# A change to a kernel

A Trainium2 kernel in raw Bass. Each change is traced through the code before it is run; then its result is given, and at the end why.

## The inputs

From the reference program:

~~~python
kernel_name = 'mk_recurrent_d2_jaxref_r8_415e50'
~~~

The reference program's inputs, by name, type and shape:

~~~text
L0_attn_x: float32 [8, 512, 128]
L0_attn_Wg: float32 [128, 128]
L0_attn_bg: float32 [128]
L0_attn_Wv: float32 [128, 128]
L0_attn_bv: float32 [128]
L0_attn_Wd: float32 [128, 128]
L0_attn_bd: float32 [128]
L0_ffn_macro_w: float32 [128, 4]
L0_ffn_micro_w: float32 [4, 128, 2]
L0_ffn_gate_w: float32 [8, 128, 256]
L0_ffn_up_w: float32 [8, 128, 256]
L0_ffn_down_w: float32 [8, 256, 128]
L1_attn_Wq: float32 [128, 128]
L1_attn_bq: float32 [128]
L1_attn_Wk: float32 [128, 128]
L1_attn_bk: float32 [128]
L1_attn_Wv: float32 [128, 128]
L1_attn_bv: float32 [128]
L1_attn_Wo: float32 [128, 128]
L1_attn_bo: float32 [128]
L1_ffn_gate_w: float32 [8, 128]
L1_ffn_w1: float32 [8, 128, 128]
L1_ffn_w2: float32 [8, 128, 128]
L1_ffn_w3: float32 [8, 128, 128]
L1_ffn_w1s: float32 [1, 128, 128]
L1_ffn_w2s: float32 [1, 128, 128]
L1_ffn_w3s: float32 [1, 128, 128]
~~~

## The kernel

This version passes the check below. Parts that the changes do not touch are left out, as marked.

~~~python
from contextlib import ExitStack
import concourse.bass as bass
from concourse import mybir
ALU = mybir.AluOpType
ACT = mybir.ActivationFunctionType
AX_X = mybir.AxisListType.X
F32 = mybir.dt.float32
I32 = mybir.dt.int32
U32 = mybir.dt.uint32
P = 128
SEQS = 8
TPS = 4
SEQ = TPS * P
TILES = SEQS * TPS
HALVES = 2
HT = TILES // HALVES
HSEQ = SEQS // HALVES
GROUPS = 4
EPG = 2
F0 = 256
FT = HT + GROUPS - 1
SORTED = HALVES * FT
ROW = P + EPG
HC = EPG * F0 // P
E1 = 8
PAIRS = E1 // 2
UNITS = PAIRS + 1
USEQ = UNITS * TPS
GU0 = EPG * F0
W0 = 2 * GU0 + HC * P
NR = GROUPS + GROUPS * EPG
RING = 3
BANKS = (0, 1, 7)
SCORE_BANKS = (6, 4, 5, 6)
EXP_AT = 13
DVE_TURNS = (12, 13)
LN_EPS = 1e-5
TOPK_EPS = 1e-9
ATT_EPS = 1e-6
MAGIC = float(1 << 23)
C_ID, C_LOWER, C_CAUSAL, C_ONES = (i * P for i in range(4))
C_FALL = C_CAUSAL + SEQ
C_TILE = C_FALL + E1
CONSTS = C_TILE + FT
# ... lines 45 to 47 left out
):
    ctx = ExitStack()
    with ctx:
        def sb(name, shape, dt=F32):
            return ctx.enter_context(nc.sbuf_tensor(name, shape, dt))
        def sem(name):
            return ctx.enter_context(nc.semaphore(name))
        sorted_rows = nc.dram_tensor("sorted_rows", [SORTED * P, ROW], F32, kind="Internal").ap()
        sorted_y = nc.dram_tensor("sorted_y", [SORTED * P, P], F32, kind="Internal").ap()
# ... lines 57 to 60 left out
        ps = ctx.enter_context(nc.psum_tensor("ps", [P, 8, 512], F32))
        cst = sb("cst", [P, CONSTS])
        ident = cst[:, C_ID:C_ID + P]
        lower = cst[:, C_LOWER:C_LOWER + P]
        ones = cst[:, C_ONES:C_ONES + P]
        fall = cst[:, C_FALL:C_FALL + E1]
        r0 = sb("r0", [P, NR])
# ... lines 68 to 81 left out
        minus_half = sb("minus_half", [P, 2 * TPS])
        minus_one = sb("minus_one", [P, 1])
        zero_rows = sb("zero_rows", [P, 2 * ROW])
        warm = sb("warm", [P, 1])
        xa = sb("xa", [P, TILES, P])
        xnT = sb("xnT", [P, SEQS * SEQ])
        sorted_sb = sb("sorted_sb", [P, FT + TILES, ROW])
        rows = sorted_sb[:, FT:FT + TILES, :]
        slot = sb("slot", [P, TILES], U32)
        group = sb("group", [1, SORTED], I32)
        sT = sb("sT", [P, TILES, P])
        ya = xnT[:, :].rearrange("p (t d) -> p t d", d=P)
        st = sb("st", [P, HT, 6])
        mv = sb("mv", [P, HT, 2])
        var = sb("var", [P, HT])
        rstd = sb("rstd", [P, HT])
        xnb = sb("xnb", [P, HT, P])
        lgT = sb("lgT", [NR, 2, SEQ])
        th_r = sb("th_r", [P, HT, NR])
        sc_r = sb("sc_r", [P, HT, NR])
        best = sb("best", [P, HT])
        best_e = sb("best_e", [P, HT])
        mfac = sb("mfac", [P, HT])
        ohg = sb("ohg", [P, HT, GROUPS])
        cum = sb("cum", [P, GROUPS, HT])
        cnt = sb("cnt", [P, GROUPS])
        tot = sb("tot", [P, 2 * GROUPS])
        ntile = sb("ntile", [P, GROUPS])
        ends = sb("ends", [P, GROUPS])
# ... lines 111 to 128 left out
        gy = sb("gy", [P, SEQ])
        st1 = sb("st1", [P, TPS, 6])
        mv1 = sb("mv1", [P, TPS, 2])
        var1 = sb("var1", [P, TPS])
        rstd1 = sb("rstd1", [P, TPS])
        xn1 = sb("xn1", [P, TPS, P])
        xn1T = sb("xn1T", [P, SEQ])
        xc = sb("xc", [P, TPS, P])
        expq, linq = tg, tv
        qT = sb("qT", [P, SEQ])
        kT = sb("kT", [P, SEQ])
        vo = sb("vo", [P, TPS, P + 1])
        at = xnb[:, :, :].rearrange("p (s t) d -> p s (t d)", s=TPS)
        lg = sb("lg", [P, TPS, E1])
        e1 = sb("e1", [P, TPS, E1])
        pr = sb("pr", [P, TPS, E1])
        rq = sb("rq", [P, TPS, E1])
        oh1 = sb("oh1", [P, TPS, E1])
        oh2 = sb("oh2", [P, TPS, E1])
        rm = sb("rm", [P, TPS])
        rs = sb("rs", [P, TPS])
        score = sb("score", [P, TPS, E1])
        den = sb("den", [P, TPS])
        s1 = sb("s1", [P, TPS, P])
        sg1 = sb("sg1", [P, RING, 2 * P])
# ... lines 154 to 158 left out
        names = """dummy_set warm x_in consts_in attn0_in attn1_in experts0_in experts1_in zeroed zero_tile pool_const
            chain vars rstds normed turned xnT_ready routed lgT_ready lg_turned scored rows_ready
            counted placed slots_ready group_ready bias0_ready bias1_ready
            rec_mm rec_act rec_x rec_scan rec_turned rec_out fused fused_out
            f_row f_turned f_w f_xT f_gate f_up f_sg f_h f_hT f_hTs f_down f_y gathered
            c_chain c_gy c_var c_rstd c_xn c_turned c_xT c_copy c_q c_k c_lin c_expq c_qkT
# ... lines 165 to 170 left out
        def wait(eng, name, value):
            if not (isinstance(value, int) and value <= 0):
                eng.wait_ge(s[name] if isinstance(name, str) else name, value)
        FREE = 16
        scattered = [sem(f"scattered{h}") for h in range(HALVES)]
        def tile_of(tiles, n):
            return tiles[bass.ds(n, 1)].rearrange("o p c -> (o p) c")
        def seq_of(tiles, q):
            return tiles[:, bass.ds(q * TPS, TPS), :]
        def tile_at(tiles, n):
            return tiles[:, bass.ds(n, 1), :].rearrange("p o c -> p (o c)")
        def before_in_ring(j, u):
            if u >= RING:
                return USEQ * j + u - RING + 1
            if isinstance(j, int) and j == 0:
                return 0
            return USEQ * (j - 1) + max(v for v in range(USEQ) if v % RING == u) + 1
        block = ctx.enter_context(nc.Block())
        @block.sync
        def _(sp):
            for q in range(HSEQ):
                sp.dma_start(xa[:, TPS * q:TPS * (q + 1), :], x_t[q]).then_inc(s["x_in"], 16)
            sp.dma_start(cst[:, :], consts).then_inc(s["consts_in"], 16)
            sp.dma_start(r0[:, :], router0).then_inc(s["consts_in"], 16)
            sp.wait_ge(s["x_in"], 16 * HSEQ)
            for q in range(HSEQ, SEQS):
                sp.dma_start(xa[:, TPS * q:TPS * (q + 1), :], x_t[q]).then_inc(s["x_in"], 16)
            sp.dma_start(a0w[:, :], attn0_w).then_inc(s["attn0_in"], 16)
            sp.dma_start(a0b[:, :], attn0_b).then_inc(s["attn0_in"], 16)
            sp.wait_ge(s["zero_tile"], 1)
            sp.dma_start(sorted_rows.rearrange("(p n r) c -> p n (r c)", p=P, r=2),
                         zero_rows[:, :].unsqueeze(1).broadcast_to([P, SORTED // 2, 2 * ROW])).then_inc(s["zeroed"], 16)
            for to, src in ((a1w, attn1_w), (a1b, attn1_b), (wo, wo1), (bo, bo1)):
                sp.dma_start(to[:, :], src).then_inc(s["attn1_in"], 16)
            sp.dma_start(w0s[:, :], experts0).then_inc(s["experts0_in"], 16)
            sp.dma_start(vg_w[:, P:P + E1], w13[:, (2 * E1 + 2) * P:]).then_inc(s["experts1_in"], 16)
            sp.dma_start(w13s[:, :], w13[:, 0:(2 * E1 + 2) * P]).then_inc(s["experts1_in"], 16)
            sp.dma_start(w2s[:, :], w2).then_inc(s["experts1_in"], 16)
            for h in range(HALVES):
                sp.wait_ge(scattered[h], 16 * HT)
                n = slice(FT * h, FT * (h + 1))
                sp.dma_start(sorted_sb[:, n, :], rows_t[:, n, :]).then_inc(sorted_in[h], 16)
            for h in range(HALVES):
                sp.wait_ge(s["f_y"], FT * (h + 1))
                n = slice(FT * h, FT * (h + 1))
                sp.dma_start(y_t[:, n, :], sorted_sb[:, n, 0:P]).then_inc(y_stored[h], 16)
            with sp.Fori(0, SEQS) as b:
                for t in range(TPS):
                    sp.wait_ge(s["m_xo"], b * TPS + t + 1)
                    sp.dma_start(tile_of(out_t, b * TPS + t), xo[:, t % 2, :]).then_inc(o_stored[t % 2], 16)
            for par in range(2):
                sp.wait_ge(o_stored[par], FREE + 16 * TILES // 2)
            for h in range(HALVES):
                sp.wait_ge(y_stored[h], 16)
        @block.gpsimd
        def _(pool):
            pool.memset(minus_half[:, :], -0.5).then_inc(s["pool_const"], 1)
            pool.memset(zero_rows[:, :], 0.0).then_inc(s["zero_tile"], 1)
            pool.memset(vo[:, :, P:P + 1], 1.0).then_inc(s["pool_const"], 1)
            pool.memset(minus_one[:, :], -1.0).then_inc(s["pool_const"], 1)
            pool.wait_ge(s["pool_const"], 3)
            for i in range(2 * HALVES):
                pool.wait_ge(s["vars"], i + 1)
                if i >= 2:
                    pool.wait_ge(s["normed"], 2 * (i - 1))
                part = slice((i % 2) * 2 * TPS, (i % 2 + 1) * 2 * TPS)
                pool.tensor_tensor(rstd[:, part], var[:, part], minus_half[:, :], ALU.pow).then_inc(s["rstds"], 1)
            pool.wait_ge(s["zeroed"], 16)
            for h in range(HALVES):
                pool.wait_ge(s["slots_ready"], h + 1)
                pool.wait_ge(s["rows_ready"], HSEQ * (h + 1))
                for t in range(HT * h, HT * (h + 1)):
                    pool.indirect_dma_start(
                        sorted_rows, bass.IndirectOffsetOnAxis(ap=slot[:, t:t + 1], axis=0),
                        rows[:, t, :], None).then_inc(scattered[h], 16)
            def gather(b):
                if b % HSEQ == 0:
                    pool.wait_ge(y_stored[b // HSEQ], 16)
                if b > 0:
                    pool.wait_ge(s["gathered"], 16 * TPS * b)
                for t in range(TPS * b, TPS * (b + 1)):
                    pool.indirect_dma_start(
                        ya[:, t, :], None, sorted_y[0:FT * P * (b // HSEQ + 1)],
                        bass.IndirectOffsetOnAxis(ap=slot[:, t:t + 1], axis=0)).then_inc(s["gathered"], 16)
            def row_at_hand(n, par):
                wait(pool, "f_turned", n - 1)
                wait(pool, "f_w", n - 1)
                pool.tensor_copy(srow[:, par, :], tile_at(sorted_sb, n)).then_inc(s["f_row"], 1)
            def rows_at_hand(i):
                for par in range(2):
                    row_at_hand(2 * i + par, par)
            mid = FT // 2
            pool.wait_ge(sorted_in[0], 16)
            rows_at_hand(0)
            with pool.Fori(1, mid) as i:
                rows_at_hand(i)
            pool.wait_ge(sorted_in[1], 16)
            late = SORTED // 2 - HSEQ
            with pool.Fori(mid, late) as i:
                rows_at_hand(i)
            for b in range(HSEQ):
                rows_at_hand(late + b)
                gather(b)
            gather(HSEQ)
            for b in range(SEQS):
                pool.wait_ge(s["c_var"], b + 1)
                pool.tensor_tensor(rstd1[:, :], var1[:, :], minus_half[:, 0:TPS], ALU.pow).then_inc(s["c_rstd"], 1)
                if HSEQ + 1 + b < SEQS:
                    gather(HSEQ + 1 + b)
                pool.wait_ge(s["c_xT"], b + 1)
                for t in range(TPS):
                    if b > 0:
                        pool.wait_ge(s["m_gu"], USEQ * (b - 1) + UNITS * (t + 1))
                    pool.tensor_copy(xc[:, t, :], xn1T[:, t * P:(t + 1) * P]).then_inc(s["c_copy"], 1)
        @block.scalar
        def _(act):
            act.wait_ge(s["dummy_set"], 1)
            nc.scalar.activation(dummy[:, 1:2], dummy[:, 0:1], ACT.Silu).then_inc(s["warm"], 1)
            def xnT_out(h, j):
                act.wait_ge(s["turned"], HSEQ * h + j + 1)
                q = HSEQ * h + j
                nc.scalar.copy(xnT[:, q * SEQ:(q + 1) * SEQ], ps[:, j, :]).then_inc(s["xnT_ready"], 1)
            def lgT_out(h, j):
                act.wait_ge(s["routed"], HSEQ * h + j + 1)
                if HSEQ * h + j >= 2:
                    act.wait_ge(s["lg_turned"], HSEQ * h + j - 1)
                nc.scalar.copy(lgT[:, j % 2, :], ps[0:NR, 4 + j % 2, :]).then_inc(s["lgT_ready"], 1)
            for h in range(HALVES):
                xnT_out(h, 0)
                xnT_out(h, 1)
                lgT_out(h, 0)
                lgT_out(h, 1)
                xnT_out(h, 2)
                xnT_out(h, 3)
                lgT_out(h, 2)
                lgT_out(h, 3)
                act.wait_ge(s["lg_turned"], HSEQ * (h + 1))
                nc.scalar.activation(th_r[:, :, :], ps[:, 6, 0:HT * NR].rearrange("p (t r) -> p t r", r=NR),
                                     ACT.Tanh, scale=0.5).then_inc(s["scored"], 1)
                for j in range(HSEQ):
                    t = HT * h + TPS * j
                    nc.scalar.copy(rows[:, t:t + TPS, 0:P], xnb[:, TPS * j:TPS * (j + 1), :]).then_inc(s["rows_ready"], 1)
            act.wait_ge(s["bias0_ready"], 1)
            def rec_tanh(q, par):
                act.wait_ge(s["rec_mm"], q + 1)
                wait(act, "rec_scan", q - 1)
                nc.scalar.activation(tg[:, par, :], ps[:, 3 * par, :], ACT.Tanh, bias=a0bh[:, 0:1], scale=0.5)
                nc.scalar.activation(tv[:, par, :], ps[:, 3 * par + 1, :], ACT.Tanh, bias=a0b[:, 1:2])
                nc.scalar.activation(td[:, par, :], ps[:, 3 * par + 2, :], ACT.Tanh, bias=a0bh[:, 2:3],
                                     scale=0.5).then_inc(s["rec_act"], 1)
            def rec_out(q, par):
                act.wait_ge(s["rec_turned"], q + 1)
                nc.scalar.copy(seq_of(sT, q), ps[:, 6 + par, :].rearrange("p (t d) -> p t d", d=P)).then_inc(s["rec_out"], 1)
            def rec_pair(i):
                rec_tanh(2 * i, 0)
                if not (isinstance(i, int) and i == 0):
                    rec_out(2 * i - 1, 1)
                rec_tanh(2 * i + 1, 1)
                rec_out(2 * i, 0)
            rec_pair(0)
            with act.Fori(1, SEQS // 2) as i:
                rec_pair(i)
            rec_out(SEQS - 1, 1)
            def sxT_out(n, par):
                act.wait_ge(s["f_turned"], n + 1)
                nc.scalar.copy(sxT[:, par, :], ps[:, 7, 0:P]).then_inc(s["f_xT"], 1)
            def gate_silu(n, par):
                act.wait_ge(s["f_gate"], n + 1)
                wait(act, "f_h", n - 1)
                nc.scalar.activation(sg0[:, par, :], ps[:, par, :], ACT.Silu).then_inc(s["f_sg"], 1)
            def h0T_out(n, par):
                act.wait_ge(s["f_hT"], n + 1)
                nc.scalar.copy(h0T[:, par, :], ps[:, 4 + par, :]).then_inc(s["f_hTs"], 1)
            def experts0_slot(n, par, before=1, after=1):
                gate_silu(n, par)
                if after:
                    sxT_out(n + 1, 1 - par)
                if before:
                    h0T_out(n - 1, 1 - par)
# ... lines 350 to 358 left out
            def front(k, u):
# ... lines 360 to 363 left out
                if u == 8:
                    act.wait_ge(s["c_turned"], k + 1)
                    wait(act, "c_copy", TPS * k)
                    nc.scalar.copy(xn1T[:, :], ps[:, 4, :]).then_inc(s["c_xT"], 1)
                for at_u, i, name in ((9, 0, "c_q"), (10, 1, "c_k")):
                    if u == at_u:
# ... lines 370 to 394 left out
            def unit_hT(j, u):
                n = USEQ * j + u
                w = 2 * P if u % UNITS < PAIRS else P
                act.wait_ge(s["m_hT"], n + 1)
                if u - 1 in DVE_TURNS:
                    act.wait_ge(s["m_hTs"], n)
                nc.scalar.copy(h1T[:, u % 2, 0:w], ps[:, 2, 0:w]).then_inc(s["m_hTs"], 1)
            def final_silu(j, t):
                act.wait_ge(s["m_y"], USEQ * j + UNITS * (t + 1))
                if t >= 2:
                    act.wait_ge(s["m_of"], TPS * j + t - 1)
                else:
                    wait(act, "m_of", TPS * j + t - 1)
                nc.scalar.activation(gf[:, t % 2, :], ps[:, 3, 0:P], ACT.Silu).then_inc(s["m_gf"], 1)
            def step(k, fronts=True, tiles=True, before=True):
                for u in range(USEQ):
                    if tiles:
                        unit_silu(k - 1, u)
                        if (before or u >= 2) and u - 2 not in DVE_TURNS:
                            unit_hT(k - 1, u - 2)
                        if (u - 2) % UNITS == 0 and (before or u > 2):
                            final_silu(k - 1, (u - 2) // UNITS - 1)
                    if fronts:
                        front(k, u)
            act.wait_ge(s["bias1_ready"], 1)
            act.wait_ge(s["pool_const"], 3)
            step(0, tiles=False)
            step(1, before=False)
            with act.Fori(2, SEQS) as k:
                step(k)
            step(SEQS, fronts=False)
            unit_hT(SEQS - 1, USEQ - 2)
            unit_hT(SEQS - 1, USEQ - 1)
            final_silu(SEQS - 1, TPS - 1)
        @block.tensor
        def _(pe):
            pe.wait_ge(s["consts_in"], 32)
            def turn_xn(h, j):
                pe.wait_ge(s["normed"], HSEQ * h + j + 1)
                for t in range(TPS):
                    last = pe.transpose(ps[:, j, t * P:(t + 1) * P], xnb[:, TPS * j + t, :], ident)
                last.then_inc(s["turned"], 1)
            def route(h, j):
                q = HSEQ * h + j
                pe.wait_ge(s["xnT_ready"], q + 1)
                if q >= 2:
                    pe.wait_ge(s["lgT_ready"], q - 1)
                pe.matmul(ps[0:NR, 4 + j % 2, :], r0[:, :], xnT[:, q * SEQ:(q + 1) * SEQ],
                          start=True, stop=True).then_inc(s["routed"], 1)
            def turn_logits(h, j):
                pe.wait_ge(s["lgT_ready"], HSEQ * h + j + 1)
                if h > 0 and j == 0:
                    pe.wait_ge(s["scored"], h)
                for t in range(TPS):
                    c = (TPS * j + t) * NR
                    last = pe.transpose(ps[:, 6, c:c + NR], lgT[:, j % 2, t * P:(t + 1) * P], ident[0:NR, 0:NR])
                last.then_inc(s["lg_turned"], 1)
            for h in range(HALVES):
                turn_xn(h, 0)
                turn_xn(h, 1)
                route(h, 0)
                route(h, 1)
                turn_xn(h, 2)
                turn_xn(h, 3)
                turn_logits(h, 0)
                turn_logits(h, 1)
                route(h, 2)
                route(h, 3)
                turn_logits(h, 2)
                turn_logits(h, 3)
                pe.wait_ge(s["counted"], h + 1)
                pe.matmul(ps[:, 7, 0:GROUPS], lower, cum[:, :, HT - 1], start=True, stop=True)
                pe.matmul(ps[:, 7, GROUPS:2 * GROUPS], ones, cum[:, :, HT - 1], start=True, stop=True).then_inc(s["placed"], 1)
            pe.wait_ge(s["attn0_in"], 32)
            def rec_project(q, par):
                wait(pe, "rec_act", q - 1)
                for i in range(3):
                    last = pe.matmul(ps[:, 3 * par + i, :], a0w[:, i * P:(i + 1) * P],
                                     xnT[:, bass.ds(q * SEQ, SEQ)], start=True, stop=True)
                last.then_inc(s["rec_mm"], 1)
            def rec_turn(q, par):
                pe.wait_ge(s["rec_scan"], q + 1)
                for t in range(TPS):
                    last = pe.transpose(ps[:, 6 + par, t * P:(t + 1) * P], scan[:, par, t * P:(t + 1) * P], ident)
                last.then_inc(s["rec_turned"], 1)
            def rec_pair(i):
                rec_project(2 * i, 0)
                if not (isinstance(i, int) and i == 0):
                    rec_turn(2 * i - 1, 1)
                rec_project(2 * i + 1, 1)
                rec_turn(2 * i, 0)
            rec_pair(0)
            with pe.Fori(1, SEQS // 2) as i:
                rec_pair(i)
            rec_turn(SEQS - 1, 1)
            pe.wait_ge(s["rec_out"], SEQS)
            pe.wait_ge(s["attn1_in"], 16 * 4)
            pe.wait_ge(s["bias1_ready"], 1)
            pe.matmul(ps[:, 6, 0:P], a1w[:, 2 * P:3 * P], wo[:, :], start=True, stop=True)
            pe.matmul(ps[:, 6, P:2 * P], bv_cols[:, :], wo[:, :], start=True, stop=True).then_inc(s["fused"], 1)
            pe.wait_ge(s["experts0_in"], 16)
            pe.wait_ge(s["group_ready"], HALVES)
            at_hand = [pe.alloc_register(f"at_hand{par}") for par in range(2)]
            behind = [pe.alloc_register(f"behind{par}") for par in range(2)]
            def group_of(reg):
                return pe.snap(reg, min_val=0, max_val=(GROUPS - 1) * W0)
            def turn_rows(n, par):
                pe.wait_ge(s["f_row"], n + 1)
                pe.transpose(ps[:, 7, 0:P], srow[:, par, 0:P], ident).then_inc(s["f_turned"], 1)
            def gate(n, par):
                g = group_of(at_hand[par])
                pe.wait_ge(s["f_xT"], n + 1)
                pe.matmul(ps[:, par, :], sxT[:, par, :], w0s[:, bass.ds(g, GU0)],
                          start=True, stop=True).then_inc(s["f_gate"], 1)
            def up(n, par):
                g = group_of(at_hand[par])
                pe.matmul(ps[:, 2 + par, :], sxT[:, par, :], w0s[:, bass.ds(g + GU0, GU0)],
                          start=True, stop=True).then_inc(s["f_up"], 1)
            def turn_h0(n, par):
                pe.wait_ge(s["f_h"], n + 1)
                for c in range(HC):
                    last = pe.transpose(ps[:, 4 + par, c * P:(c + 1) * P], h0[:, par, c * P:(c + 1) * P], ident)
                last.then_inc(s["f_hT"], 1)
            def down(n, par):
                g = group_of(behind[par])
                pe.wait_ge(s["f_hTs"], n + 1)
                wait(pe, "f_y", n)
                for c in range(HC):
                    last = pe.matmul(ps[:, 6, 0:P], h0T[:, par, c * P:(c + 1) * P],
                                     w0s[:, bass.ds(g + 2 * GU0 + c * P, P)], start=(c == 0), stop=(c == HC - 1))
                last.then_inc(s["f_down"], 1)
            def experts0_slot(n, par, before=2, after=1):
                gate(n, par)
                if before > 1:
                    down(n - 2, par)
                pe.reg_mov(behind[par], at_hand[par])
                if after:
                    turn_rows(n + 1, 1 - par)
                up(n, par)
                if after:
                    pe.reg_load(at_hand[1 - par], group[0:1, bass.ds(n + 1, 1)])
                if before > 0:
                    turn_h0(n - 1, 1 - par)
# ... lines 538 to 552 left out
            def front(k, u):
                if u == 8:
                    pe.wait_ge(s["c_xn"], k + 1)
                    for t in range(TPS):
                        last = pe.transpose(ps[:, 4, t * P:(t + 1) * P], xn1[:, t, :], ident)
                    last.then_inc(s["c_turned"], 1)
                if u == 9:
                    pe.wait_ge(s["c_xT"], k + 1)
                    wait(pe, "c_s1", k)
                    pe.matmul(ps[:, 5, :], a1w[:, 0:P], xn1T[:, :], start=True, stop=True).then_inc(s["c_q"], 1)
                if u == 10:
                    pe.matmul(ps[:, 6, :], a1w[:, P:2 * P], xn1T[:, :], start=True, stop=True).then_inc(s["c_k"], 1)
                for at_u, bank, pair in ((11, 4, 0), (12, 5, 1)):
                    if u == at_u:
                        if pair:
                            pe.wait_ge(s["c_lin"], 2 * k + 1)
                        for t in (2 * pair, 2 * pair + 1):
                            o = (t % 2) * (P + E1)
                            last = pe.matmul(ps[:, bank, o:o + P + E1], xn1T[:, t * P:(t + 1) * P], vg_w[:, :],
                                             start=True, stop=True)
                        last.then_inc(s["c_v"], 1)
            def scores(k, sr):
                if sr == 0:
                    pe.wait_ge(s["c_qkT"], 2 * (k + 1))
                    pe.wait_ge(s["c_lg"], 2 * (k + 1))
                if sr == 3:
                    pe.wait_ge(s["c_at"], TPS * k + 1)
                pe.matmul(ps[:, SCORE_BANKS[sr], 0:SEQ - sr * P], kT[:, sr * P:(sr + 1) * P], qT[:, sr * P:SEQ],
                          start=True, stop=True).then_inc(s["c_a"], 1)
            def attend(j):
                pe.wait_ge(s["c_at"], TPS * (j + 1))
                for c in range(TPS):
                    o = (c % 2) * (P + 1)
                    for sr in range(c + 1):
                        last = pe.matmul(ps[:, 5 + c // 2, o:o + P + 1], at[:, sr, c * P:(c + 1) * P], vo[:, sr, :],
                                         start=(sr == 0), stop=(sr == c))
                last.then_inc(s["c_num"], 1)
            def unit_gu(j, u):
                t, p = divmod(u, UNITS)
                w = 4 * P if p < PAIRS else 2 * P
                if p == 0:
                    pe.wait_ge(s["c_copy"], TPS * j + t + 1)
                wait(pe, "m_h", before_in_ring(j, u))
                pe.matmul(ps[:, BANKS[u % RING], 0:w], xc[:, t, :], w13s[:, 4 * P * p:4 * P * p + w],
                          start=True, stop=True).then_inc(s["m_gu"], 1)
            def unit_turn(j, u):
                n = USEQ * j + u
                pe.wait_ge(s["m_h"], n + 1)
                wait(pe, "m_hTs", n)
                for e in range(2 if u % UNITS < PAIRS else 1):
                    last = pe.transpose(ps[:, 2, e * P:(e + 1) * P], h1[:, u % USEQ % RING, e * P:(e + 1) * P], ident)
                last.then_inc(s["m_hT"], 1)
            def unit_down(j, u):
                t, p = divmod(u, UNITS)
                n = USEQ * j + u
                pe.wait_ge(s["m_hTs"], n + 1)
                if p == 0:
                    pe.wait_ge(s["m_gf"], FREE + TPS * j + t)
                for e in range(2 if p < PAIRS else 1):
                    last = pe.matmul(ps[:, 3, 0:P], h1T[:, u % 2, e * P:(e + 1) * P],
                                     w2s[:, (2 * p + e) * P:(2 * p + e + 1) * P],
                                     start=(p == 0 and e == 0), stop=(p == PAIRS))
                last.then_inc(s["m_y"], 1)
            def step(k, fronts=True, tiles=True, before=True):
                for u in range(USEQ):
                    if tiles:
# ... lines 619 to 627 left out
                    if fronts:
                        front(k, u)
            step(0, tiles=False)
            step(1, before=False)
            with pe.Fori(2, SEQS) as k:
                step(k)
            step(SEQS, fronts=False)
            unit_turn(SEQS - 1, USEQ - 2)
            unit_down(SEQS - 1, USEQ - 3)
            unit_turn(SEQS - 1, USEQ - 1)
            unit_down(SEQS - 1, USEQ - 2)
            unit_down(SEQS - 1, USEQ - 1)
        @block.vector
        def _(dve):
            chain = [0]
            def link(ins):
                chain[0] += 1
                ins.then_inc(s["chain"], 1)
                dve.wait_ge(s["chain"], chain[0])
            nc.vector.memset(dummy[:, :], 0.0).then_inc(s["dummy_set"], 1)
            dve.sem_inc(s["m_gf"], FREE)
            for par in range(2):
                dve.sem_inc(o_stored[par], FREE)
            def stats(h):
                dve.wait_ge(s["x_in"], 16 * HSEQ * (h + 1))
                for i in range(2):
                    r = range(2 * TPS * i, 2 * TPS * (i + 1))
                    for t in r:
                        last = nc.vector.bn_stats(st[:, t, :], xa[:, HT * h + t, :])
                    link(last)
                    for t in r:
                        last = nc.vector.bn_aggr(mv[:, t, :], st[:, t, :])
                    link(last)
                    nc.vector.tensor_scalar(var[:, r.start:r.stop], mv[:, r.start:r.stop, 1], LN_EPS, None,
                                            ALU.add).then_inc(s["vars"], 1)
            def normalise(h):
                if h > 0:
                    dve.wait_ge(s["turned"], HSEQ * h)
                    dve.wait_ge(s["rows_ready"], HSEQ * h)
                for j in range(HSEQ):
                    if j % 2 == 0:
                        dve.wait_ge(s["rstds"], 2 * h + j // 2 + 1)
                    for t in range(TPS * j, TPS * (j + 1)):
                        last = nc.vector.tensor_scalar(xnb[:, t, :], xa[:, HT * h + t, :], mv[:, t, 0:1], rstd[:, t:t + 1],
                                                       ALU.subtract, ALU.mult)
                    last.then_inc(s["normed"], 1)
            def slots(h):
                dve.wait_ge(s["scored"], h + 1)
                link(nc.vector.tensor_scalar(sc_r[:, :, :], th_r[:, :, :], 0.5, 0.5, ALU.mult, ALU.add))
                macro = sc_r[:, :, 0:GROUPS]
                micro = sc_r[:, :, GROUPS:NR].rearrange("p t (g e) -> p t g e", e=EPG)
                to_groups = [P, HT, GROUPS]
                link(nc.vector.tensor_reduce(best[:, :], macro, AX_X, ALU.max))
                link(nc.vector.tensor_tensor(ohg[:, :, :], macro, best[:, :].unsqueeze(2).broadcast_to(to_groups), ALU.is_ge))
                link(nc.vector.tensor_tensor(ohg[:, :, :], ohg[:, :, :],
                                             fall[:, E1 - GROUPS:E1].unsqueeze(1).broadcast_to(to_groups), ALU.mult))
                link(nc.vector.tensor_reduce(best_e[:, :], ohg[:, :, :], AX_X, ALU.max))
                link(nc.vector.tensor_tensor(ohg[:, :, :], ohg[:, :, :],
                                             best_e[:, :].unsqueeze(2).broadcast_to(to_groups), ALU.is_equal))
                if h > 0:
                    dve.wait_ge(s["placed"], h)
                for g in range(GROUPS):
                    last = nc.vector.tensor_tensor_scan(cum[:, g, :], ones[:, 0:HT], ohg[:, :, g], 0.0, ALU.mult, ALU.add)
                last.then_inc(s["counted"], 1)
                link(nc.vector.tensor_tensor(usum[:, :, :], micro[:, :, :, 0], micro[:, :, :, 1], ALU.add))
                link(nc.vector.tensor_scalar(usum[:, :, :], usum[:, :, :], TOPK_EPS, None, ALU.add))
                link(nc.vector.reciprocal(usum[:, :, :], usum[:, :, :]))
                link(nc.vector.tensor_scalar(mfac[:, :], best[:, :], TOPK_EPS, None, ALU.add))
                link(nc.vector.reciprocal(mfac[:, :], mfac[:, :]))
                link(nc.vector.tensor_tensor(mfac[:, :], mfac[:, :], best[:, :], ALU.mult))
                link(nc.vector.tensor_tensor(usum[:, :, :], usum[:, :, :],
                                             mfac[:, :].unsqueeze(2).broadcast_to(to_groups), ALU.mult))
                link(nc.vector.tensor_tensor(usum[:, :, :], usum[:, :, :], ohg[:, :, :], ALU.mult))
                link(nc.vector.tensor_tensor(uw[:, :, :, :], micro,
                                             usum[:, :, :].unsqueeze(3).broadcast_to([P, HT, GROUPS, EPG]), ALU.mult))
                nc.vector.tensor_reduce(rows[:, HT * h:HT * (h + 1), P:ROW], uw[:, :, :, :].rearrange("p t g e -> p t e g"),
                                        AX_X, ALU.add)
                dve.wait_ge(s["placed"], h + 1)
                link(nc.vector.tensor_copy(tot[:, :], ps[:, 7, 0:2 * GROUPS]))
                link(nc.vector.tensor_scalar(ntile[:, :], tot[:, GROUPS:2 * GROUPS], 1.0 / P, (P / 2 - 0.5) / P,
                                             ALU.mult, ALU.add))
                link(nc.vector.tensor_scalar(ntile[:, :], ntile[:, :], MAGIC, MAGIC, ALU.add, ALU.subtract))
                link(nc.vector.tensor_tensor_scan(ends[:, :], ones[:, 0:GROUPS], ntile[:, :], 0.0, ALU.mult, ALU.add))
                link(nc.vector.tensor_tensor(base[:, :], ends[:, :], ntile[:, :], ALU.subtract))
                link(nc.vector.scalar_tensor_tensor(base[:, :], base[:, :], float(P), tot[:, 0:GROUPS], ALU.mult, ALU.add))
                link(nc.vector.tensor_scalar(base[:, :], base[:, :], float(h * FT * P - 1), None, ALU.add))
                link(nc.vector.tensor_tensor(where[:, :, :], cum[:, :, :],
                                             base[:, :].unsqueeze(2).broadcast_to([P, GROUPS, HT]), ALU.add))
                link(nc.vector.tensor_tensor(where[:, :, :], where[:, :, :], ohg[:, :, :].rearrange("p t g -> p g t"), ALU.mult))
                link(nc.vector.tensor_reduce(slot_f[:, :], where[:, :, :].rearrange("p g t -> p t g"), AX_X, ALU.add))
                nc.vector.tensor_copy(slot[:, HT * h:HT * (h + 1)], slot_f[:, :]).then_inc(s["slots_ready"], 1)
                link(nc.vector.tensor_tensor(past[0:1, :, :],
                                             cst[0:1, C_TILE:C_TILE + FT].unsqueeze(2).broadcast_to([1, FT, GROUPS - 1]),
                                             ends[0:1, 0:GROUPS - 1].unsqueeze(1).broadcast_to([1, FT, GROUPS - 1]), ALU.is_ge))
                link(nc.vector.tensor_reduce(group_f[:, :], past[0:1, :, :], AX_X, ALU.add))
                link(nc.vector.tensor_scalar(group_f[:, :], group_f[:, :], float(W0), None, ALU.mult))
                nc.vector.tensor_copy(group[:, FT * h:FT * (h + 1)], group_f[:, :]).then_inc(s["group_ready"], 1)
            stats(0)
            normalise(0)
            stats(1)
            dve.wait_ge(s["consts_in"], 32)
            slots(0)
            normalise(1)
            dve.wait_ge(s["attn0_in"], 32)
            nc.vector.tensor_scalar(a0bh[:, :], a0b[:, :], 0.5, None, ALU.mult).then_inc(s["bias0_ready"], 1)
            dve.wait_ge(s["attn1_in"], 16 * 4)
            nc.vector.tensor_scalar(a1b1[:, :], a1b[:, 0:2], 1.0, None, ALU.add)
            nc.vector.tensor_scalar(bv_cols[:, :], ones, a1b[:, 2:3], None, ALU.mult).then_inc(s["bias1_ready"], 1)
            slots(1)
            def rec_scan(q, par):
                dve.wait_ge(s["rec_act"], q + 1)
                nc.vector.tensor_scalar(td[:, par, :], td[:, par, :], 0.499, 0.5, ALU.mult, ALU.add).then_inc(s["rec_x"], 1)
                nc.vector.scalar_tensor_tensor(tg[:, par, :], tg[:, par, :], 1.0, tv[:, par, :],
                                               ALU.add, ALU.mult).then_inc(s["rec_x"], 1)
                dve.wait_ge(s["rec_x"], 2 * q + 2)
                wait(dve, "rec_turned", q - 1)
                nc.vector.tensor_tensor_scan(scan[:, par, :], td[:, par, :], tg[:, par, :], 0.0,
                                             ALU.mult, ALU.add).then_inc(s["rec_scan"], 1)
            def rec_pair(i):
                rec_scan(2 * i, 0)
                rec_scan(2 * i + 1, 1)
            rec_pair(0)
            with dve.Fori(1, SEQS // 2) as i:
                rec_pair(i)
            dve.wait_ge(s["fused"], 1)
            nc.vector.tensor_copy(vg_w[:, 0:P], ps[:, 6, 0:P])
            nc.vector.tensor_copy(bv_wo[:, :], ps[:, 6, P:2 * P]).then_inc(s["fused_out"], 1)
            def weights(n, par):
                dve.wait_ge(s["f_row"], n + 1)
                wait(dve, "f_h", n - 1)
                nc.vector.tensor_copy(sw[:, par, :], srow[:, par, P:ROW]).then_inc(s["f_w"], 1)
            def hidden(n, par):
                dve.wait_ge(s["f_sg"], n + 1)
                wait(dve, "f_hT", n - 1)
                dve.wait_ge(s["f_w"], n + 1)
                dve.wait_ge(s["f_up"], n + 1)
                for e in range(EPG):
                    c = slice(e * F0, (e + 1) * F0)
                    last = nc.vector.scalar_tensor_tensor(h0[:, par, c], sg0[:, par, c], sw[:, par, e:e + 1],
                                                          ps[:, 2 + par, c], ALU.mult, ALU.mult)
                last.then_inc(s["f_h"], 1)
            def result(n):
                dve.wait_ge(s["f_down"], n + 1)
                nc.vector.tensor_copy(tile_at(sorted_sb, n)[:, 0:P], ps[:, 6, 0:P]).then_inc(s["f_y"], 1)
            def experts0_slot(n, par, before=2, after=1):
                if after:
                    weights(n + 1, 1 - par)
                if before > 1:
                    result(n - 2)
                hidden(n, par)
# ... lines 778 to 787 left out
            R_AT = (1, 1, 1, 1, 0, 0, 0, 0, 0, 0, 0, 0, 1, 0, 2, 4, 2, 3, 3, 1)
            R_STEPS = sum(R_AT)
            def front(k, u):
                n = [R_STEPS * k + sum(R_AT[:u])]
                def then(ins):
                    n[0] = n[0] + 1
                    ins.then_inc(s["c_chain"], 1)
                    dve.wait_ge(s["c_chain"], n[0])
                g3 = gy[:, :].rearrange("p (t d) -> p t d", d=P)
                if u == 0:
                    dve.wait_ge(s["c_gy"], k + 1)
                    then(nc.vector.tensor_tensor(g3, g3, seq_of(sT, k), ALU.mult))
                if u == 1:
                    then(nc.vector.scalar_tensor_tensor(seq_of(xa, k), g3, 0.5, seq_of(xa, k), ALU.mult, ALU.add))
                if u == 2:
                    for t in range(TPS):
                        last = nc.vector.bn_stats(st1[:, t, :], xa[:, bass.ds(k * TPS + t, 1), :].rearrange("p o d -> p (o d)"))
                    then(last)
                if u == 3:
# ... lines 807 to 828 left out
                def widened(a):
                    return a[:, :].unsqueeze(2).broadcast_to([P, TPS, E1])
# ... lines 831 to 858 left out
            def masked(k, sr):
                dve.wait_ge(s["c_a"], TPS * k + sr + 1)
                w = SEQ - sr * P
                nc.vector.tensor_tensor(at[:, sr, sr * P:SEQ], ps[:, SCORE_BANKS[sr], 0:w], cst[:, C_CAUSAL:C_CAUSAL + w],
                                        ALU.mult).then_inc(s["c_at"], 1)
# ... lines 864 to 890 left out
            def unit_hT(j, u):
                n = USEQ * j + u
                w = 2 * P if u % UNITS < PAIRS else P
                dve.wait_ge(s["m_hT"], n + 1)
                nc.vector.tensor_copy(h1T[:, u % 2, 0:w], ps[:, 2, 0:w]).then_inc(s["m_hTs"], 1)
            def final(j, t):
                par = t % 2
                m = TPS * j + t
                dve.wait_ge(s["m_gf"], FREE + m + 1)
                if t == 0:
                    dve.wait_ge(s["c_s1"], j + 1)
                nc.vector.tensor_tensor(of[:, par, :], gf[:, par, :], s1[:, t % TPS, :], ALU.mult).then_inc(s["m_of"], 1)
                dve.wait_ge(s["m_of"], m + 1)
                dve.wait_ge(o_stored[par], FREE + 16 * (2 * j + t // 2))
                nc.vector.tensor_tensor(xo[:, par, :], of[:, par, :], tile_at(xa, m), ALU.add).then_inc(s["m_xo"], 1)
            def step(k, fronts=True, tiles=True, before=True):
                for u in range(USEQ):
                    if tiles:
# ... lines 909 to 926 left out
def kernel(**inputs):
# ... lines 928 to 940 left out
    def columns(*names):
        return np.stack([f[n] for n in names], axis=1)
# ... lines 943 to 950 left out
    arrays = {
# ... lines 952 to 960 left out
        "bo1": np.tile(f["L1_attn_bo"], (P, 1)),
# ... lines 962 to 966 left out
    for name, a in arrays.items():
        a = np.ascontiguousarray(a)
        named[f"in_{name}"] = a
        args.append(nc.dram_tensor(f"in_{name}", a.shape, mb.dt.from_np(a.dtype), kind="ExternalInput").ap())
    args.append(nc.dram_tensor("out_x", arrays["x"].shape, mb.dt.from_np(arrays["x"].dtype), kind="ExternalOutput").ap())
# ... lines 972 to 975 left out
~~~

## The check

Each version is built for the chip and then run in the instruction-level simulator with its race detector on. The run must end, and the outputs must be finite and agree with the reference within bounds. A version can fail by a data race, a semaphore race, a deadlock, NaN or inf, wrong values, a read of memory that it has not written, or a refusal by the build. The simulator fills memory that was never written with NaN and refuses most reads of bytes that still belong to an earlier tile.

## Change 1, to the kernel above

~~~diff
--- before.py
+++ after.py
@@ -91,11 +91,12 @@
         group = sb("group", [1, SORTED], I32)
         sT = sb("sT", [P, TILES, P])
         ya = xnT[:, :].rearrange("p (t d) -> p t d", d=P)
-        st = sb("st", [P, HT, 6])
-        mv = sb("mv", [P, HT, 2])
-        var = sb("var", [P, HT])
-        rstd = sb("rstd", [P, HT])
-        xnb = sb("xnb", [P, HT, P])
+        st = sb("st", [P, TILES, 6])
+        mv = sb("mv", [P, TILES, 2])
+        var = sb("var", [P, TILES])
+        rstd = sb("rstd", [P, TILES])
+        xnb0 = sb("xnb0", [P, HT, P])
+        xnb = (xnb0, sT[:, 0:HT, :])
         lgT = sb("lgT", [NR, 2, SEQ])
         th_r = sb("th_r", [P, HT, NR])
         sc_r = sb("sc_r", [P, HT, NR])
@@ -138,7 +139,7 @@
         qT = sb("qT", [P, SEQ])
         kT = sb("kT", [P, SEQ])
         vo = sb("vo", [P, TPS, P + 1])
-        at = xnb[:, :, :].rearrange("p (s t) d -> p s (t d)", s=TPS)
+        at = xnb0[:, :, :].rearrange("p (s t) d -> p s (t d)", s=TPS)
         lg = sb("lg", [P, TPS, E1])
         e1 = sb("e1", [P, TPS, E1])
         pr = sb("pr", [P, TPS, E1])
@@ -231,9 +232,7 @@
             pool.wait_ge(s["pool_const"], 3)
             for i in range(2 * HALVES):
                 pool.wait_ge(s["vars"], i + 1)
-                if i >= 2:
-                    pool.wait_ge(s["normed"], 2 * (i - 1))
-                part = slice((i % 2) * 2 * TPS, (i % 2 + 1) * 2 * TPS)
+                part = slice(i * 2 * TPS, (i + 1) * 2 * TPS)
                 pool.tensor_tensor(rstd[:, part], var[:, part], minus_half[:, :], ALU.pow).then_inc(s["rstds"], 1)
             pool.wait_ge(s["zeroed"], 16)
             for h in range(HALVES):
@@ -271,17 +270,16 @@
             for b in range(HSEQ):
                 rows_at_hand(late + b)
                 gather(b)
-            gather(HSEQ)
             for b in range(SEQS):
                 pool.wait_ge(s["c_var"], b + 1)
                 pool.tensor_tensor(rstd1[:, :], var1[:, :], minus_half[:, 0:TPS], ALU.pow).then_inc(s["c_rstd"], 1)
-                if HSEQ + 1 + b < SEQS:
-                    gather(HSEQ + 1 + b)
                 pool.wait_ge(s["c_xT"], b + 1)
                 for t in range(TPS):
                     if b > 0:
                         pool.wait_ge(s["m_gu"], USEQ * (b - 1) + UNITS * (t + 1))
                     pool.tensor_copy(xc[:, t, :], xn1T[:, t * P:(t + 1) * P]).then_inc(s["c_copy"], 1)
+                    if t == 0 and HSEQ + b < SEQS:
+                        gather(HSEQ + b)
         @block.scalar
         def _(act):
             act.wait_ge(s["dummy_set"], 1)
@@ -309,7 +307,7 @@
                                      ACT.Tanh, scale=0.5).then_inc(s["scored"], 1)
                 for j in range(HSEQ):
                     t = HT * h + TPS * j
-                    nc.scalar.copy(rows[:, t:t + TPS, 0:P], xnb[:, TPS * j:TPS * (j + 1), :]).then_inc(s["rows_ready"], 1)
+                    nc.scalar.copy(rows[:, t:t + TPS, 0:P], xnb[h][:, TPS * j:TPS * (j + 1), :]).then_inc(s["rows_ready"], 1)
             act.wait_ge(s["bias0_ready"], 1)
             def rec_tanh(q, par):
                 act.wait_ge(s["rec_mm"], q + 1)
@@ -321,15 +319,16 @@
             def rec_out(q, par):
                 act.wait_ge(s["rec_turned"], q + 1)
                 nc.scalar.copy(seq_of(sT, q), ps[:, 6 + par, :].rearrange("p (t d) -> p t d", d=P)).then_inc(s["rec_out"], 1)
-            def rec_pair(i):
-                rec_tanh(2 * i, 0)
-                if not (isinstance(i, int) and i == 0):
-                    rec_out(2 * i - 1, 1)
-                rec_tanh(2 * i + 1, 1)
-                rec_out(2 * i, 0)
-            rec_pair(0)
+            def rec_pair(i, first=False):
+                for par in range(2):
+                    rec_tanh(2 * i + par, par)
+                    if not first:
+                        rec_out(2 * i + par - 2, par)
+            rec_pair(0, first=True)
+            act.wait_ge(s["rows_ready"], SEQS)
             with act.Fori(1, SEQS // 2) as i:
                 rec_pair(i)
+            rec_out(SEQS - 2, 0)
             rec_out(SEQS - 1, 1)
             def sxT_out(n, par):
                 act.wait_ge(s["f_turned"], n + 1)
@@ -432,7 +431,7 @@
             def turn_xn(h, j):
                 pe.wait_ge(s["normed"], HSEQ * h + j + 1)
                 for t in range(TPS):
-                    last = pe.transpose(ps[:, j, t * P:(t + 1) * P], xnb[:, TPS * j + t, :], ident)
+                    last = pe.transpose(ps[:, j, t * P:(t + 1) * P], xnb[h][:, TPS * j + t, :], ident)
                 last.then_inc(s["turned"], 1)
             def route(h, j):
                 q = HSEQ * h + j
@@ -449,9 +448,14 @@
                     c = (TPS * j + t) * NR
                     last = pe.transpose(ps[:, 6, c:c + NR], lgT[:, j % 2, t * P:(t + 1) * P], ident[0:NR, 0:NR])
                 last.then_inc(s["lg_turned"], 1)
+            def place(h):
+                pe.wait_ge(s["counted"], h + 1)
+                pe.matmul(ps[:, 7, 0:GROUPS], lower, cum[:, :, HT - 1], start=True, stop=True)
+                pe.matmul(ps[:, 7, GROUPS:2 * GROUPS], ones, cum[:, :, HT - 1], start=True, stop=True).then_inc(s["placed"], 1)
             for h in range(HALVES):
-                turn_xn(h, 0)
-                turn_xn(h, 1)
+                if h == 0:
+                    turn_xn(h, 0)
+                    turn_xn(h, 1)
                 route(h, 0)
                 route(h, 1)
                 turn_xn(h, 2)
@@ -462,9 +466,10 @@
                 route(h, 3)
                 turn_logits(h, 2)
                 turn_logits(h, 3)
-                pe.wait_ge(s["counted"], h + 1)
-                pe.matmul(ps[:, 7, 0:GROUPS], lower, cum[:, :, HT - 1], start=True, stop=True)
-                pe.matmul(ps[:, 7, GROUPS:2 * GROUPS], ones, cum[:, :, HT - 1], start=True, stop=True).then_inc(s["placed"], 1)
+                if h == 0:
+                    turn_xn(1, 0)
+                    turn_xn(1, 1)
+                place(h)
             pe.wait_ge(s["attn0_in"], 32)
             def rec_project(q, par):
                 wait(pe, "rec_act", q - 1)
@@ -477,15 +482,15 @@
                 for t in range(TPS):
                     last = pe.transpose(ps[:, 6 + par, t * P:(t + 1) * P], scan[:, par, t * P:(t + 1) * P], ident)
                 last.then_inc(s["rec_turned"], 1)
-            def rec_pair(i):
-                rec_project(2 * i, 0)
-                if not (isinstance(i, int) and i == 0):
-                    rec_turn(2 * i - 1, 1)
-                rec_project(2 * i + 1, 1)
-                rec_turn(2 * i, 0)
-            rec_pair(0)
+            def rec_pair(i, first=False):
+                for par in range(2):
+                    rec_project(2 * i + par, par)
+                    if not first:
+                        rec_turn(2 * i + par - 2, par)
+            rec_pair(0, first=True)
             with pe.Fori(1, SEQS // 2) as i:
                 rec_pair(i)
+            rec_turn(SEQS - 2, 0)
             rec_turn(SEQS - 1, 1)
             pe.wait_ge(s["rec_out"], SEQS)
             pe.wait_ge(s["attn1_in"], 16 * 4)
@@ -651,9 +656,9 @@
             def stats(h):
                 dve.wait_ge(s["x_in"], 16 * HSEQ * (h + 1))
                 for i in range(2):
-                    r = range(2 * TPS * i, 2 * TPS * (i + 1))
+                    r = range(HT * h + 2 * TPS * i, HT * h + 2 * TPS * (i + 1))
                     for t in r:
-                        last = nc.vector.bn_stats(st[:, t, :], xa[:, HT * h + t, :])
+                        last = nc.vector.bn_stats(st[:, t, :], xa[:, t, :])
                     link(last)
                     for t in r:
                         last = nc.vector.bn_aggr(mv[:, t, :], st[:, t, :])
@@ -661,14 +666,12 @@
                     nc.vector.tensor_scalar(var[:, r.start:r.stop], mv[:, r.start:r.stop, 1], LN_EPS, None,
                                             ALU.add).then_inc(s["vars"], 1)
             def normalise(h):
-                if h > 0:
-                    dve.wait_ge(s["turned"], HSEQ * h)
-                    dve.wait_ge(s["rows_ready"], HSEQ * h)
                 for j in range(HSEQ):
                     if j % 2 == 0:
                         dve.wait_ge(s["rstds"], 2 * h + j // 2 + 1)
                     for t in range(TPS * j, TPS * (j + 1)):
-                        last = nc.vector.tensor_scalar(xnb[:, t, :], xa[:, HT * h + t, :], mv[:, t, 0:1], rstd[:, t:t + 1],
+                        n = HT * h + t
+                        last = nc.vector.tensor_scalar(xnb[h][:, t, :], xa[:, n, :], mv[:, n, 0:1], rstd[:, n:n + 1],
                                                        ALU.subtract, ALU.mult)
                     last.then_inc(s["normed"], 1)
             def slots(h):
@@ -725,9 +728,9 @@
             stats(0)
             normalise(0)
             stats(1)
+            normalise(1)
             dve.wait_ge(s["consts_in"], 32)
             slots(0)
-            normalise(1)
             dve.wait_ge(s["attn0_in"], 32)
             nc.vector.tensor_scalar(a0bh[:, :], a0b[:, :], 0.5, None, ALU.mult).then_inc(s["bias0_ready"], 1)
             dve.wait_ge(s["attn1_in"], 16 * 4)
~~~

### Trace

**Step 1. The diff, hunk by hunk.**
- Buffers: `st`, `mv`, `var`, `rstd` grow from HT=16 to TILES=32 columns. `xnb` becomes `(xnb0, sT[:, 0:HT, :])`, so half 1 lies in `sT` tiles 0..15. `at` views `xnb0`.
- Pool: the `normed` wait goes and `part` covers 8 columns per i. `gather(HSEQ)` and the later gathers move after the first `xc` copy of each b.
- ACT: `rows` copies read `xnb[h]`. `rec_pair` becomes tanh(q), then out(q-2). A `rows_ready` wait for 8 precedes the loop. `rec_out(6)` is added to the tail.
- PE: `turn_xn` reads `xnb[h]`. `turn_xn(1,0)` and `turn_xn(1,1)` (banks 0, 1) move before `place(0)`. `rec_pair` becomes project(q), then turn(q-2). `rec_turn(6)` is added to the tail.
- DVE: `stats` and `normalise` use absolute tile columns. The `turned` and `rows_ready` waits are removed. `normalise(1)` moves before `slots(0)`.

**Step 2. Sizes and operands.** Growth per partition is 384 + 128 + 64 + 64 = 640 bytes, with `xnb0` replacing `xnb` at equal size. `sT` is fp32 SBUF, legal for DVE writes and for PE and ACT reads.

**Step 3. Pool powers.** For i=0..3, `part` is 0:8, 8:16, 16:24, 24:32. `stats(h)` writes `var` over r = 0:8, 8:16 for h=0 and 16:24, 24:32 for h=1, each incrementing `vars`. `pool.wait_ge(s["vars"], i + 1)` matches, and no column is rewritten, so the lost `normed` wait guarded only the old reuse. `normalise(1)` waits for `rstds` 3 and 4 and reads columns 16..31. Closed.

**Step 4. Does moving `normalise(1)` ahead of `slots(0)` expose `th_r`?** ACT rewrites `th_r` in half 1 after `lg_turned` 8. DVE reads it first thing in `slots(0)`. `normalise(1)` no longer proves that read is done. PE, however, runs `place(0)` with `pe.wait_ge(s["counted"], h + 1)` before `route(1,0)`. `counted` comes from a scan after the linked read of `th_r`, and `lg_turned` 5..8 come after `place(0)`. Closed. `cum` keeps its `placed` wait.

**Step 5. Early transposes into banks 0 and 1.** `turn_xn(1,0)` overwrites bank 0, which ACT's `xnT_out(0,0)` read. PE has already passed `route(0,0)` and `route(0,1)`, which wait for `xnT_ready` 1 and 2. Banks 2 and 3 are covered by `route(0,2)` and `route(0,3)`. `turn_xn(1,0)` needs `normed` 5, which depends on `stats(1)` and Pool only, not on `place(0)`; no cycle. `turned` counts keep their order.

**Step 6. `sT` as half 1 of `xnb`.** DVE writes tiles 0..15, PE reads them in `turn_xn(1,*)`, ACT reads them for `rows`. The first overwrite is `rec_out(0)` in the loop. ACT has waited for `turned` 8 in `xnT_out(1,3)` and then for `rows_ready` 8, which its own eight copies produce. So PE's and ACT's reads precede the overwrite. Closed. The half 0 buffer is no longer overwritten by `normalise(1)`, so its removed waits are not needed.

**Step 7. Recurrence counts: does it deadlock?** PE: P0 P1 | P2 T0 P3 T1 | P4 T2 P5 T3 | P6 T4 P7 T5 | T6 T7. ACT: A0 A1 | A2 O0 A3 O1 | A4 O2 A5 O3 | A6 O4 A7 O5 | O6 O7. DVE: S0 to S7.
P2 waits for `rec_act` 1 (A0). A2 waits for `rec_mm` 3 and `rec_scan` 1. S2 waits for `rec_act` 3 and `rec_turned` 1; T0 waits for `rec_scan` 1. All can proceed. P4 needs A2; T2 needs S2. P7 needs A5; T6 needs S6. No cycle.

**Step 8. Buffers of the recurrence.** `td`, `tg`, `tv` half par: A(q) waits for S(q-2). `scan` half par: S(q) waits for `rec_turned` q-1, which is T(q-2). Projection banks: P(q) waits for `rec_act` q-1, which is A(q-2). These close.

**Step 9. Banks 6 and 7: who orders O(q-2) before T(q)?** T(q) writes `ps[:, 6 + par, ...]`, and O(q-2) reads the same bank through `nc.scalar.copy(seq_of(sT, q), ps[:, 6 + par, :]...)`. `rec_turn` waits only on `pe.wait_ge(s["rec_scan"], q + 1)`. S(q) waits for `rec_act` q+1 (A(q) complete) and `rec_turned` q-1.

In the old order, ACT ran O(q-2) before A(q): for q=3, A2 O1 A3 O2, so `rec_act` 4 came after O1 in the strict FIFO. In the new order, A(q) stands before O(q-2): A2, then O0.

For q=2: T2 follows P4, which waits for `rec_act` 3, meaning A2. T2 waits for `rec_scan` 3, meaning S2, which also needs only A2 and T0. O0 comes after A2 on ACT, and it increments `rec_out`, which PE first waits for after the whole recurrence (`pe.wait_ge(s["rec_out"], SEQS)`).

**Step 10. Is there a transitive path?** The first ACT increment after O0 is A3's `rec_act` 4. Who waits for 4 before T2? P5 does (`wait(pe, "rec_act", 4)`), but it stands after T2. S3 does, but T2 needs only `rec_scan` 3. `rec_mm` and `rec_turned` come from PE itself. No path exists. The same gap holds in a middle trip, T4 against O2, and at the tail: T7 waits for S7, hence A7, while O5 follows A7.

Timing makes a clash unlikely: O0 can start right after A2, while T2 waits for three matmuls of P4 and three DVE operations of S2. But that is only duration, not a wait. The Trainium skill's PSUM page states that the hardware does not arbitrate a TensorE write against a ScalarE read in one bank and quadrant, and asks for a semaphore guard by bank.

**Step 11. Remaining places.** The moved gathers run b=0..3 with gathers 4..7, in order, with `gathered` waits 16·4·b unchanged; gather 4 still waits for `y_stored[1]`. The unseen `front` consumer is left out, but each of these gathers is issued at least four sequences before its own. T0 into bank 6 follows the `th_r` read through `rec_act` 1, and T1 into bank 7 follows DVE's `tot` copy through S1.

**Step 12. Weighing.** Every other alias closes. The unordered pair T(q) against O(q-2) on banks 6 and 7 exists on every schedule, first as T2 against O0. A race detector that goes by semaphore order should report it; the values would probably still be right by timing. The forecast is a data race on PSUM.

Verdict before the run: it fails with a data race (chance of passing: 15 in 100).

### Result

The version failed with a data race.

~~~text
PsumBankConflict: PSUM bank conflict (core 0): PE WRITE(ps) and the earlier Activation READ(ps) both use PSUM bank 6, partitions 0-31, and nothing orders them: the earlier instruction is Activation instruction #37 and engine PE is only synchronized with Activation instructions through #36.
Prior Instruction I-604 : ACT TensorCopy out=[dt.float32@sT_set:R[Activation_tmp_613][[4096, 128], [1, 512]]] in=[dt.float32@ps_set+3072:[[4096, 128], [1, 512]]]  update:S[rec_out]++1
Current Instruction I-1335 :  PE Matmult wait:S[rec_scan]>=R[PE_tmp_1322] out=[dt.float32@ps_set+3072:[[4096, 128], [1, 128]]] in=[dt.float32@cst_set:[[795, 128], [1, 128]], dt.float32@scan_set:[[1024, 128], [1, 128]]] start_tensor_calc=True stop_tensor_calc=True is_transpose=True tile_size=(128, 128) tile_position=(0, 0) 
~~~

## Trying a fix

Steps 9 and 10 found it. The reader I-604 is ACT's `rec_out` copy, Activation #37; the writer I-1335 is PE's `rec_turn`, waiting on `rec_scan`, which proves Activation only through #36. DVE's `rec_scan(q)` can carry the missing `rec_out` count q - 1 to PE.

~~~diff
--- before.py
+++ after.py
@@ -744,5 +744,5 @@
                                                ALU.add, ALU.mult).then_inc(s["rec_x"], 1)
                 dve.wait_ge(s["rec_x"], 2 * q + 2)
-                wait(dve, "rec_turned", q - 1)
+                wait(dve, "rec_out", q - 1)
                 nc.vector.tensor_tensor_scan(scan[:, par, :], td[:, par, :], tg[:, par, :], 0.0,
                                              ALU.mult, ALU.add).then_inc(s["rec_scan"], 1)
~~~

S(q) now follows O(q-2), so T(q) does too through `rec_scan`, tail included. O(q-2) itself waited for `rec_turned` q - 1, so reuse of `scan` stays covered. In the DVE loop q starts at 2, so no count is below 1. O(q-2) needs only T(q-2) and A(q), hence no cycle. The main risk is a second fault in the moved gathers or in left-out lines; it looks small. Chance of passing: 88 in 100.

The patched version passed the check.

The run confirms that `rec_out` waited for in `rec_scan` supplies the order in the loop and the tail; it was not run on a chip. The patch cures the fault and keeps the new stagger. It orders slightly more than the bank needs: the scan for q writes no bank, yet it now waits for `rec_out(q-2)`. A wait in `rec_turn` is the other place, but its loop starts at turn 0, so a count of q - 1 would be -1 and 0 in the first trip and would have to be dealt with. The moved gathers were not tested alone.

## Why change 1 failed

The deciding rule is on the Trainium skill's PSUM page: a TensorE write and a ScalarE read in one bank and quadrant must be ordered by a semaphore, since the hardware does not arbitrate. Before the change, ACT ran O(q-2) ahead of A(q), so the `rec_act` count that reached PE through `rec_scan` also covered the bank's read. An actual overlap would corrupt data or raise an error; whether the two would coincide on a chip was not run.

The trace in hindsight. The forecast was right, and steps 9 and 10 decided it. The recount agrees on the 640 bytes, the `rec_act`, `rec_scan` and `rec_turned` values and the engine orders. ACT's instructions are 1 warm, 2 × 13 in the halves and 3 × 3 tanh, which makes 36, so the read in the message is O0; the trip is inferred by that count.

The result settles that the checker goes by order, not by the likely timing of step 10. That timing, and step 12's "values would probably still be right", stay guesses, not run. Step 11's account of the gathers' consumer rests on left-out `front` lines; the patched version passed with the gathers moved.

To carry over. When a software pipeline on one engine is re-staggered, recheck the reader of each reused PSUM bank or SBUF buffer against its next writer on another engine: an increment that used to follow the read on the in-order queue may now precede it, and then a wait on it no longer shows that the memory is free.
